# Rebalanced LoRA pipeline: three transpose banks, both down-projection accumulators packed in one PSUM tensor, A gather shared by Pool and Vector, PE warm-up, reordered engine loops

A Trainium2 kernel in raw Bass, reviewed for correctness before it was run.

## The reference

~~~python
import numpy as np
import jax
import jax.numpy as jnp
def _softmax(x, axis=-1):
    return jax.nn.softmax(x, axis=axis)
def _gelu(x):
    return jax.nn.gelu(x, approximate=True)
def _silu(x):
    return jax.nn.silu(x)
def _sigmoid(x):
    return jax.nn.sigmoid(x)
def _layernorm(x, axis=-1, eps=1e-05):
    m = jnp.mean(x, axis=axis, keepdims=True)
    v = jnp.var(x, axis=axis, keepdims=True)
    return (x - m) / jnp.sqrt(v + eps)
def _scatter_add(tgt, idx, src, axis=0):
    return tgt.at[idx].add(src)
def _segment_sum(src, seg, n):
    return jax.ops.segment_sum(src, seg, n)
kernel_name = 'mk_cond_resid_d1_seqx_r4_3d6235'
def setup_inputs(seed: int=0):
    np.random.seed(seed)
    _w = jnp.asarray
    def _rec_inputs():
        import jax
        import jax.numpy as jnp
        _rk = jax.random.key(seed)
        x = -0.000125 + 0.9999 * jax.random.normal(jax.random.fold_in(_rk, 1), (64, 64, 1024), jnp.float32)
        _lenS = 64 - jax.random.randint(jax.random.fold_in(_rk, 7), (64,), 0, max(1, 64 // 4) + 1, jnp.int32)
        _lenS2 = 64 - jax.random.randint(jax.random.fold_in(_rk, 8), (64,), 0, max(1, 64 // 4) + 1, jnp.int32)
        itok_B_3_7 = jax.random.randint(jax.random.fold_in(_rk, 11), (64,), 3, 8, jnp.int32)
        return (x, itok_B_3_7)
    x, itok_B_3_7 = _rec_inputs()
    def _L0_cond_setup():
        import jax, jax.numpy as jnp
        import numpy as np
        RANK = 16
        ALPHA = 16.0
        SCALING = ALPHA / RANK
        N_ADAPTERS = 8
        IN_F = 1024
        OUT_F = 1024
        BATCH = 4
        SEQ = 512
        key = jax.random.key(seed)
        kx, ka, kb, ki = jax.random.split(key, 4)
        x = jax.random.normal(kx, (BATCH, SEQ, IN_F), dtype=jnp.float32)
        A = jax.random.normal(ka, (N_ADAPTERS, OUT_F, RANK), dtype=jnp.float32) * 0.02
        B = jax.random.normal(kb, (N_ADAPTERS, RANK, IN_F), dtype=jnp.float32) * 0.02
        adapter_ids = jax.random.randint(ki, (BATCH,), 0, N_ADAPTERS, dtype=jnp.int32)
        return {'x': x, 'A': A, 'B': B, 'adapter_ids': adapter_ids}
    _L0_cond_all = _L0_cond_setup()
    _L0_cond_in = {k: v for k, v in _L0_cond_all.items() if k in ('A', 'B')}
    del _L0_cond_all
    return {'x': x, 'itok_B_3_7': itok_B_3_7, 'L0_cond_A': _L0_cond_in['A'], 'L0_cond_B': _L0_cond_in['B']}
def reference(x, itok_B_3_7, L0_cond_A, L0_cond_B):
    import jax
    import jax.numpy as jnp
    def _L0_cond_ref(x, A, B, adapter_ids):
        import jax, jax.numpy as jnp
        import numpy as np
        RANK = 16
        ALPHA = 16.0
        SCALING = ALPHA / RANK
        N_ADAPTERS = 8
        IN_F = 1024
        OUT_F = 1024
        BATCH = 4
        SEQ = 512
        B_sel = B[adapter_ids]
        A_sel = A[adapter_ids]
        Bx = jnp.einsum('bni,bri->bnr', x, B_sel)
        out = jnp.einsum('bnr,bor->bno', Bx, A_sel)
        return out * SCALING
    x = x + _L0_cond_ref(x, L0_cond_A, L0_cond_B, itok_B_3_7)
    return x
_drawn_inputs = setup_inputs
def setup_inputs(seed=0):
    import zlib
    import numpy as np
    out = dict(_drawn_inputs(seed))
    spreads = {}
    factors = {}
    for name, (base, spread) in spreads.items():
        noise = np.random.default_rng([zlib.crc32(name.encode()), seed]).standard_normal(out[name].shape)
        drawn = base * np.exp(spread * noise) if base else spread * noise
        out[name] = jnp.asarray(drawn.astype(out[name].dtype))
    for name, factor in factors.items():
        out[name] = (out[name] * factor).astype(out[name].dtype)
    return out
~~~

## The kernel before

This version passed the check below.

~~~python
from contextlib import ExitStack
import numpy as np
import concourse.bass as bass
from concourse import mybir
def lora_kernel(nc: bass.Bass, x: bass.AP, ids: bass.AP, a_in: bass.AP, b_in: bass.AP, out: bass.AP):
    F32, F32R, I32 = mybir.dt.float32, mybir.dt.float32r, mybir.dt.int32
    ALU = mybir.AluOpType
    SEQS, SEQ, D = x.shape
    ADAPTERS, RANK, _ = b_in.shape
    P = 128
    CHUNKS = D // P
    PER_TILE = P // SEQ
    DUO_SEQS = 2 * PER_TILE
    DUOS = SEQS // DUO_SEQS
    TILES = 2 * DUOS
    BANK = 512
    HALF = CHUNKS // 2
    HALVES = D // BANK
    J = BANK // P
    QUAD = 2 * RANK
    K_UP = 4 * RANK
    UNITS = 4
    B_UNITS = 2
    A_BANKS = 4
    A_BY_ACT = (1, 3, 5, 7)
    A_BY_DVE = (0, 2, 4, 6)
    B_HOME, A_HOME, PARTS_HOME = TILES - 1, TILES - 2, TILES - 6
    B_OWN = CHUNKS * RANK
    rows = x.rearrange("s t d -> (s t) d").rearrange("(n p) d -> p n d", p=P)
    out_rows = out.rearrange("s t d -> (s t) d").rearrange("(n p) d -> p n d", p=P)
    LOADS = [(0, 1), (1, 2)] + [(t, t + 2) for t in range(2, TILES, 2)]
    LOAD_OF = {tile: n for n, (first, end) in enumerate(LOADS) for tile in range(first, end)}
    ctx = ExitStack()
    with ctx:
        def sb(name, shape, dt=F32):
            return ctx.enter_context(nc.sbuf_tensor(name, shape, dt))
        def pb(name, shape):
            return ctx.enter_context(nc.psum_tensor(name, shape, F32))
        def sem(name):
            return ctx.enter_context(nc.semaphore(name))
        x_all = sb("x_all", [P, TILES, D])
        id_row = sb("id_row", [1, SEQS], I32)
        b_table = sb("b_table", [P, ADAPTERS * B_OWN])
        a_table = sb("a_table", [P, ADAPTERS * BANK], F32R)
        ident = sb("ident", [P, P])
        x_t = [sb(f"x_t{i}", [P, CHUNKS, 2, P]) for i in range(2)]
        b_duo = [sb(f"b_duo{i}", [P, DUO_SEQS, CHUNKS, QUAD]) for i in range(2)]
        bx_parts = [sb(f"bx_parts{i}", [P, DUO_SEQS, P], F32R) for i in range(2)]
        a_duo = [sb(f"a_duo{i}", [P, DUO_SEQS, BANK], F32R) for i in range(2)]
        b_nat = x_all[:, B_HOME, :]
        a_nat = x_all[:, A_HOME, :].rearrange("p (a h j r) -> p a h j r", a=ADAPTERS, h=HALVES, j=J)
        a_parts = (x_all[:, PARTS_HOME:A_HOME, :].rearrange("p n d -> p (n d)")
                   .rearrange("p (a j h e t r) -> p a j h e t r", a=ADAPTERS, j=J, h=HALVES, e=2, t=2))
        t_bank = [pb(f"t_bank{i}", [P, BANK]) for i in range(2)]
        bx_bank = [pb(f"bx_bank{i}", [P, BANK]) for i in range(2)]
        y_banks = [pb(f"y_banks{i}", [P, D]) for i in range(2)]
        ids_loaded = sem("ids_loaded")
        a_loaded = sem("a_loaded")
        b_loaded = sem("b_loaded")
        x_loaded = [sem(f"x_loaded{n}") for n in range(len(LOADS))]
        stored = sem("stored")
        ident_steps = sem("ident_steps")
        parts_zeroed = sem("parts_zeroed")
        a_high_act = sem("a_high_act")
        a_high_dve = sem("a_high_dve")
        a_rest_dve = sem("a_rest_dve")
        a_rest_act = sem("a_rest_act")
        t_filled = sem("t_filled")
        t_copied = sem("t_copied")
        a_filled = sem("a_filled")
        a_copied_act = sem("a_copied_act")
        a_copied_dve = sem("a_copied_dve")
        a_gathered = sem("a_gathered")
        b_gathered = sem("b_gathered")
        bx_done = sem("bx_done")
        high_done = sem("high_done")
        rest_done = sem("rest_done")
        parts_done = sem("parts_done")
        y_filled = sem("y_filled")
        y_drained = sem("y_drained")
        block = ctx.enter_context(nc.Block())
        def a_bank(a):
            half = a % A_BANKS // 2
            return y_banks[a % 2][:, half * BANK:(half + 1) * BANK]
        def a_part(h, copy, part):
            return a_parts[:, :, :, h, copy, part, :]
        def a_rounded(h, copy, part):
            return a_part(h, copy, part).bitcast(F32R)
        def a_row(a):
            return a_table[:, a * BANK:(a + 1) * BANK]
        def own_tokens(duo, first_row, end_row):
            blocks = (bx_parts[duo % 2][first_row:end_row, :, :]
                      .rearrange("k (t s) (b n) -> k t (s b) n", t=2, b=PER_TILE))
            return blocks[:, :, 0::PER_TILE + 1, :]
        @block.sync
        def _(sp):
            sp.dma_start(a_nat.rearrange("p a h j r -> p a (h j r)"),
                         a_in.rearrange("a (p h j) r -> p a (h j r)", h=HALVES, j=J)).then_inc(a_loaded, 16)
            for n, (first, end) in enumerate(LOADS):
                if end > PARTS_HOME:
                    sp.wait_ge(a_filled, ADAPTERS)
                sp.dma_start(x_all[:, first:end, :], rows[:, first:end, :]).then_inc(x_loaded[n], 16)
            for tile in range(TILES):
                sp.wait_ge(y_drained, tile + 1)
                sp.dma_start(out_rows[:, tile, :], x_all[:, tile, :]).then_inc(stored, 16)
            sp.wait_ge(stored, 16 * TILES)
        @block.gpsimd
        def _(pool):
            nc.gpsimd.memset(ident[:, :], 0.0).then_inc(ident_steps, 1)
            pool.wait_ge(ident_steps, 1)
            nc.gpsimd.affine_select(out=ident[:, :], in_=ident[:, :], compare_op=ALU.not_equal, fill=1.0,
                                    base=0, pattern=[[-1, P]], channel_multiplier=1).then_inc(ident_steps, 1)
            for i in range(2):
                nc.gpsimd.memset(bx_parts[i][:, :, :].bitcast(F32), 0.0).then_inc(parts_zeroed, 1)
            pool.wait_ge(ids_loaded, 16)
            def adapters_of(duo):
                return nc.values_load_multi_w_load_instructions(
                    id_row[0:1, duo * DUO_SEQS:(duo + 1) * DUO_SEQS], engines=[pool.engine],
                    min_val=0, max_val=ADAPTERS - 1,
                    skip_runtime_bounds_check_because="the ids are indices of the adapters")[1]
            def gather_b(duo, adapters):
                if duo >= 2:
                    pool.wait_ge(bx_done, duo - 1)
                    pool.wait_ge(parts_done, duo - 1)
                for k in range(DUO_SEQS):
                    last = nc.gpsimd.tensor_copy(b_duo[duo % 2][:, k, :, :].rearrange("p c (e r) -> p c e r", e=2),
                                                 b_table[:, bass.ds(adapters[k] * B_OWN, B_OWN)]
                                                 .rearrange("p (c r) -> p c r", c=CHUNKS).unsqueeze(2)
                                                 .to_broadcast([P, CHUNKS, 2, RANK]))
                last.then_inc(b_gathered, 1)
            def gather_a(duo, adapters):
                if duo >= 2:
                    pool.wait_ge(y_filled, 2 * (duo - 1))
                    pool.wait_ge(parts_done, duo)
                for k in range(DUO_SEQS):
                    last = nc.gpsimd.tensor_copy(a_duo[duo % 2][:, k, :],
                                                 a_table[:, bass.ds(adapters[k] * BANK, BANK)])
                last.then_inc(a_gathered, 1)
            def double_parts(duo):
                pool.wait_ge(rest_done, duo + 1)
                pool.wait_ge(a_gathered, duo + 1)
                nc.gpsimd.tensor_copy(own_tokens(duo, K_UP, 2 * K_UP),
                                      own_tokens(duo, 0, K_UP)).then_inc(parts_done, 1)
            pool.wait_ge(t_copied, B_UNITS)
            here = adapters_of(0)
            gather_b(0, here)
            for duo in range(DUOS):
                if duo + 1 < DUOS:
                    after = adapters_of(duo + 1)
                    gather_b(duo + 1, after)
                if duo == 0:
                    pool.wait_ge(a_copied_act, len(A_BY_ACT))
                    pool.wait_ge(a_copied_dve, len(A_BY_DVE))
                gather_a(duo, here)
                double_parts(duo)
                here = after
        @block.tensor
        def _(pe):
            pe.wait_ge(ident_steps, 2)
            pe.wait_ge(b_loaded, 16)
            for unit in range(B_UNITS):
                for c in range(HALF):
                    last = nc.tensor.transpose(t_bank[unit][:, c * P:(c + 1) * P],
                                               b_nat[:, (unit * HALF + c) * P:(unit * HALF + c + 1) * P], ident[:, :])
                last.then_inc(t_filled, 1)
            def a_unit(a):
                if a == 0:
                    pe.wait_ge(a_high_act, HALVES)
                    pe.wait_ge(a_rest_act, 1)
                    pe.wait_ge(a_rest_dve, HALVES + 1)
                before = a - A_BANKS
                if before in A_BY_ACT:
                    pe.wait_ge(a_copied_act, A_BY_ACT.index(before) + 1)
                if before in A_BY_DVE:
                    pe.wait_ge(a_copied_dve, A_BY_DVE.index(before) + 1)
                filled = a_bank(a).rearrange("k (p j) -> k p j", j=J)
                for j in range(J):
                    part_rows = a_parts[:, a, j, :, :, :, :].rearrange("p h e t r -> p (h e t r)")
                    last = nc.tensor.transpose(filled[:, :, j], part_rows, ident[:, :])
                last.then_inc(a_filled, 1)
            def transpose_unit(duo, unit):
                tile, half = unit // 2, unit % 2
                pe.wait_ge(x_loaded[LOAD_OF[2 * duo + tile]], 16)
                pe.wait_ge(t_copied, B_UNITS + UNITS * duo + unit - 1)
                for c in range(HALF):
                    at = (half * HALF + c) * P
                    last = nc.tensor.transpose(t_bank[unit % 2][:, c * P:(c + 1) * P],
                                               x_all[:, 2 * duo + tile, at:at + P], ident[:, :])
                last.then_inc(t_filled, 1)
            def down(duo, first, end):
                if first == 0:
                    pe.wait_ge(b_gathered, duo + 1)
                    if duo >= 2:
                        pe.wait_ge(rest_done, duo - 1)
                pe.wait_ge(t_copied, B_UNITS + UNITS * duo + (3 if end <= HALF else 4))
                for c in range(first, end):
                    for k in range(DUO_SEQS):
                        tile, s = k // PER_TILE, k % PER_TILE
                        last = nc.tensor.matmul(bx_bank[duo % 2][k * QUAD:(k + 1) * QUAD, 0:SEQ],
                                                b_duo[duo % 2][:, k, c, :],
                                                x_t[duo % 2][:, c, tile, s * SEQ:(s + 1) * SEQ],
                                                start=(c == 0), stop=(c == CHUNKS - 1))
                if end == CHUNKS:
                    last.then_inc(bx_done, 1)
            def up(duo):
                pe.wait_ge(a_gathered, duo + 1)
                pe.wait_ge(parts_done, duo + 1)
                for tile in range(2):
                    if duo == 0:
                        pe.wait_ge(a_copied_act, len(A_BY_ACT))
                        pe.wait_ge(a_copied_dve, len(A_BY_DVE))
                    else:
                        pe.wait_ge(y_drained, 2 * (duo - 1) + tile + 1)
                    for s in range(PER_TILE):
                        for h in range(HALVES):
                            ranks = slice(h * K_UP, (h + 1) * K_UP)
                            k = tile * PER_TILE + s
                            last = nc.tensor.matmul(y_banks[tile][:, h * BANK:(h + 1) * BANK],
                                                    bx_parts[duo % 2][ranks, k, :], a_duo[duo % 2][ranks, k, :],
                                                    start=(s == 0), stop=(s == PER_TILE - 1))
                    last.then_inc(y_filled, 1)
            transpose_unit(0, 0)
            transpose_unit(0, 1)
            for a in range(A_BANKS):
                a_unit(a)
            transpose_unit(0, 2)
            transpose_unit(0, 3)
            for a in range(A_BANKS, ADAPTERS):
                a_unit(a)
            for duo in range(DUOS):
                if duo + 1 < DUOS:
                    transpose_unit(duo + 1, 0)
                    transpose_unit(duo + 1, 1)
                down(duo, 0, HALF)
                if duo + 1 < DUOS:
                    transpose_unit(duo + 1, 2)
                    transpose_unit(duo + 1, 3)
                down(duo, HALF, CHUNKS)
                if duo:
                    up(duo - 1)
            up(DUOS - 1)
        @block.scalar
        def _(act):
            act.dma_start(b_nat, b_in.rearrange("a r i -> (a r) i")).then_inc(b_loaded, 16)
            act.dma_start(id_row[:, :], ids.rearrange("(o s) -> o s", o=1)).then_inc(ids_loaded, 16)
            act.wait_ge(a_loaded, 16)
            for h in range(HALVES):
                nc.scalar.copy(a_rounded(h, 1, 0), a_nat[:, :, h, :, :]).then_inc(a_high_act, 1)
            act.wait_ge(a_rest_dve, 1)
            nc.scalar.copy(a_rounded(0, 1, 1), a_part(0, 0, 1)).then_inc(a_rest_act, 1)
            for unit in range(B_UNITS):
                act.wait_ge(t_filled, unit + 1)
                nc.scalar.copy(
                    b_table[:, :].rearrange("p (a c r) -> p c a r", a=ADAPTERS, c=CHUNKS)
                    [:, unit * HALF:(unit + 1) * HALF],
                    t_bank[unit][:, :].rearrange("p (c a r) -> p c a r", c=HALF, a=ADAPTERS)).then_inc(t_copied, 1)
            def copy_x(duo, unit):
                tile, half = unit // 2, unit % 2
                act.wait_ge(t_filled, B_UNITS + UNITS * duo + unit + 1)
                nc.scalar.copy(x_t[duo % 2][:, half * HALF:(half + 1) * HALF, tile, :],
                               t_bank[unit % 2][:, :].rearrange("p (c n) -> p c n", c=HALF)).then_inc(t_copied, 1)
            def copy_a(a):
                act.wait_ge(a_filled, a + 1)
                nc.scalar.copy(a_row(a), a_bank(a)).then_inc(a_copied_act, 1)
            def split_high(duo):
                act.wait_ge(bx_done, duo + 1)
                if duo < 2:
                    act.wait_ge(parts_zeroed, duo + 1)
                else:
                    act.wait_ge(y_filled, 2 * (duo - 1))
                for k in range(DUO_SEQS):
                    s = k % PER_TILE
                    last = nc.scalar.copy(bx_parts[duo % 2][0:QUAD, k, s * SEQ:(s + 1) * SEQ],
                                          bx_bank[duo % 2][k * QUAD:(k + 1) * QUAD, 0:SEQ])
                last.then_inc(high_done, 1)
            copy_x(0, 0)
            copy_x(0, 1)
            copy_a(A_BY_ACT[0])
            copy_a(A_BY_ACT[1])
            copy_x(0, 2)
            copy_x(0, 3)
            copy_a(A_BY_ACT[2])
            copy_a(A_BY_ACT[3])
            for duo in range(DUOS):
                if duo + 1 < DUOS:
                    for unit in range(UNITS):
                        copy_x(duo + 1, unit)
                split_high(duo)
        @block.vector
        def _(dve):
            dve.wait_ge(a_loaded, 16)
            for h in range(HALVES):
                nc.vector.tensor_copy(a_rounded(h, 0, 0), a_nat[:, :, h, :, :]).then_inc(a_high_dve, 1)
            for h in range(HALVES):
                dve.wait_ge(a_high_dve, h + 1)
                nc.vector.tensor_tensor(a_rounded(h, 0, 1), a_nat[:, :, h, :, :], a_part(h, 0, 0),
                                        ALU.subtract).then_inc(a_rest_dve, 1)
            dve.wait_ge(a_rest_dve, HALVES)
            nc.vector.tensor_copy(a_rounded(1, 1, 1), a_part(1, 0, 1)).then_inc(a_rest_dve, 1)
            for a in A_BY_DVE:
                dve.wait_ge(a_filled, a + 1)
                nc.vector.tensor_copy(a_row(a), a_bank(a)).then_inc(a_copied_dve, 1)
            def split_rest(duo):
                dve.wait_ge(high_done, duo + 1)
                for k in range(DUO_SEQS):
                    s = k % PER_TILE
                    cols = slice(s * SEQ, (s + 1) * SEQ)
                    last = nc.vector.tensor_tensor(bx_parts[duo % 2][QUAD:K_UP, k, cols],
                                                   bx_bank[duo % 2][k * QUAD:(k + 1) * QUAD, 0:SEQ],
                                                   bx_parts[duo % 2][0:QUAD, k, cols], ALU.subtract)
                last.then_inc(rest_done, 1)
            def add_x(duo, tile):
                dve.wait_ge(y_filled, 2 * duo + tile + 1)
                here = x_all[:, 2 * duo + tile, :].rearrange("n (p h j) -> n p h j", h=HALVES, j=J)
                product = y_banks[tile][:, :].rearrange("n (h p j) -> n p h j", h=HALVES, j=J)
                nc.vector.tensor_tensor(here, product, here, ALU.add).then_inc(y_drained, 1)
            split_rest(0)
            for duo in range(1, DUOS):
                add_x(duo - 1, 0)
                split_rest(duo)
                add_x(duo - 1, 1)
            add_x(DUOS - 1, 0)
            add_x(DUOS - 1, 1)
def kernel(x, itok_B_3_7, L0_cond_A, L0_cond_B):
    import concourse.bacc as bacc
    from concourse.bass_utils import run_bass_kernel_spmd
    nc = bacc.Bacc("TRN2", target_bir_lowering=False, num_devices=1)
    arrays, args = {}, []
    for name, a in (("x", x), ("ids", itok_B_3_7), ("A", L0_cond_A), ("B", L0_cond_B)):
        a = np.ascontiguousarray(a)
        arrays[f"in_{name}"] = a
        args.append(nc.dram_tensor(f"in_{name}", a.shape, mybir.dt.from_np(a.dtype), kind="ExternalInput").ap())
    out = nc.dram_tensor("out_y", x.shape, mybir.dt.float32, kind="ExternalOutput").ap()
    lora_kernel(nc, *args, out)
    return run_bass_kernel_spmd(nc, [arrays], core_ids=[0]).results[0]["out_y"]
~~~

## The change

The change aims to keep TensorE fed. A third transpose bank lets PE run further ahead of the ScalarE copies, and the bank it needs is freed by packing the two alternating down-projection results into one PSUM tensor. The A gather is split, with three sequences on Pool and one on Vector, and Pool gathers B two duos ahead. Dummy transposes are meant to warm the PE clock while the first loads arrive, and ScalarE serves the B table before its share of the A split.

~~~diff
--- before.py
+++ after.py
@@ -23,10 +23,13 @@
     B_UNITS = 2
     A_BANKS = 4
     A_BY_ACT = (1, 3, 5, 7)
     A_BY_DVE = (0, 2, 4, 6)
+    OWN_BY_POOL, OWN_BY_DVE = (0, 1, 2), 3
     B_HOME, A_HOME, PARTS_HOME = TILES - 1, TILES - 2, TILES - 6
     B_OWN = CHUNKS * RANK
+    WARM_UPS = 24
+    T_BANKS = 3
     rows = x.rearrange("s t d -> (s t) d").rearrange("(n p) d -> p n d", p=P)
     out_rows = out.rearrange("s t d -> (s t) d").rearrange("(n p) d -> p n d", p=P)
     LOADS = [(0, 1), (1, 2)] + [(t, t + 2) for t in range(2, TILES, 2)]
     LOAD_OF = {tile: n for n, (first, end) in enumerate(LOADS) for tile in range(first, end)}
@@ -50,10 +53,10 @@
         b_nat = x_all[:, B_HOME, :]
         a_nat = x_all[:, A_HOME, :].rearrange("p (a h j r) -> p a h j r", a=ADAPTERS, h=HALVES, j=J)
         a_parts = (x_all[:, PARTS_HOME:A_HOME, :].rearrange("p n d -> p (n d)")
                    .rearrange("p (a j h e t r) -> p a j h e t r", a=ADAPTERS, j=J, h=HALVES, e=2, t=2))
-        t_bank = [pb(f"t_bank{i}", [P, BANK]) for i in range(2)]
-        bx_bank = [pb(f"bx_bank{i}", [P, BANK]) for i in range(2)]
+        t_bank = [pb(f"t_bank{i}", [P, BANK]) for i in range(T_BANKS)]
+        bx_bank = pb("bx_bank", [P, 2, SEQ])
         y_banks = [pb(f"y_banks{i}", [P, D]) for i in range(2)]
         ids_loaded = sem("ids_loaded")
         a_loaded = sem("a_loaded")
         b_loaded = sem("b_loaded")
@@ -69,9 +72,10 @@
         t_copied = sem("t_copied")
         a_filled = sem("a_filled")
         a_copied_act = sem("a_copied_act")
         a_copied_dve = sem("a_copied_dve")
-        a_gathered = sem("a_gathered")
+        a_gathered_pool = sem("a_gathered_pool")
+        a_gathered_dve = sem("a_gathered_dve")
         b_gathered = sem("b_gathered")
         bx_done = sem("bx_done")
         high_done = sem("high_done")
         rest_done = sem("rest_done")
@@ -87,8 +91,14 @@
         def a_rounded(h, copy, part):
             return a_part(h, copy, part).bitcast(F32R)
         def a_row(a):
             return a_table[:, a * BANK:(a + 1) * BANK]
+        def own_bx(duo, k):
+            return bx_bank[k * QUAD:(k + 1) * QUAD, duo % 2, :]
+        def adapters_of(engine, first, end):
+            return nc.values_load_multi_w_load_instructions(
+                id_row[0:1, first:end], engines=[engine.engine], min_val=0, max_val=ADAPTERS - 1,
+                skip_runtime_bounds_check_because="the ids are indices of the adapters")[1]
         def own_tokens(duo, first_row, end_row):
             blocks = (bx_parts[duo % 2][first_row:end_row, :, :]
                       .rearrange("k (t s) (b n) -> k t (s b) n", t=2, b=PER_TILE))
             return blocks[:, :, 0::PER_TILE + 1, :]
@@ -112,52 +122,48 @@
                                     base=0, pattern=[[-1, P]], channel_multiplier=1).then_inc(ident_steps, 1)
             for i in range(2):
                 nc.gpsimd.memset(bx_parts[i][:, :, :].bitcast(F32), 0.0).then_inc(parts_zeroed, 1)
             pool.wait_ge(ids_loaded, 16)
-            def adapters_of(duo):
-                return nc.values_load_multi_w_load_instructions(
-                    id_row[0:1, duo * DUO_SEQS:(duo + 1) * DUO_SEQS], engines=[pool.engine],
-                    min_val=0, max_val=ADAPTERS - 1,
-                    skip_runtime_bounds_check_because="the ids are indices of the adapters")[1]
-            def gather_b(duo, adapters):
+            def gather_b(duo):
+                adapters = adapters_of(pool, duo * DUO_SEQS, (duo + 1) * DUO_SEQS)
                 if duo >= 2:
                     pool.wait_ge(bx_done, duo - 1)
-                    pool.wait_ge(parts_done, duo - 1)
                 for k in range(DUO_SEQS):
                     last = nc.gpsimd.tensor_copy(b_duo[duo % 2][:, k, :, :].rearrange("p c (e r) -> p c e r", e=2),
                                                  b_table[:, bass.ds(adapters[k] * B_OWN, B_OWN)]
                                                  .rearrange("p (c r) -> p c r", c=CHUNKS).unsqueeze(2)
                                                  .to_broadcast([P, CHUNKS, 2, RANK]))
                 last.then_inc(b_gathered, 1)
+                return adapters
             def gather_a(duo, adapters):
                 if duo >= 2:
                     pool.wait_ge(y_filled, 2 * (duo - 1))
-                    pool.wait_ge(parts_done, duo)
-                for k in range(DUO_SEQS):
+                for k in OWN_BY_POOL:
                     last = nc.gpsimd.tensor_copy(a_duo[duo % 2][:, k, :],
                                                  a_table[:, bass.ds(adapters[k] * BANK, BANK)])
-                last.then_inc(a_gathered, 1)
+                last.then_inc(a_gathered_pool, 1)
             def double_parts(duo):
                 pool.wait_ge(rest_done, duo + 1)
-                pool.wait_ge(a_gathered, duo + 1)
                 nc.gpsimd.tensor_copy(own_tokens(duo, K_UP, 2 * K_UP),
                                       own_tokens(duo, 0, K_UP)).then_inc(parts_done, 1)
             pool.wait_ge(t_copied, B_UNITS)
-            here = adapters_of(0)
-            gather_b(0, here)
+            here = gather_b(0)
+            after = gather_b(1)
+            pool.wait_ge(a_copied_act, len(A_BY_ACT))
+            pool.wait_ge(a_copied_dve, len(A_BY_DVE))
+            gather_a(0, here)
             for duo in range(DUOS):
+                here = after
+                if duo + 2 < DUOS:
+                    after = gather_b(duo + 2)
+                double_parts(duo)
                 if duo + 1 < DUOS:
-                    after = adapters_of(duo + 1)
-                    gather_b(duo + 1, after)
-                if duo == 0:
-                    pool.wait_ge(a_copied_act, len(A_BY_ACT))
-                    pool.wait_ge(a_copied_dve, len(A_BY_DVE))
-                gather_a(duo, here)
-                double_parts(duo)
-                here = after
+                    gather_a(duo + 1, here)
         @block.tensor
         def _(pe):
             pe.wait_ge(ident_steps, 2)
+            for _ in range(WARM_UPS):
+                nc.tensor.transpose(t_bank[0][:, 0:P], ident[:, :], ident[:, :])
             pe.wait_ge(b_loaded, 16)
             for unit in range(B_UNITS):
                 for c in range(HALF):
                     last = nc.tensor.transpose(t_bank[unit][:, c * P:(c + 1) * P],
@@ -179,32 +185,32 @@
                     last = nc.tensor.transpose(filled[:, :, j], part_rows, ident[:, :])
                 last.then_inc(a_filled, 1)
             def transpose_unit(duo, unit):
                 tile, half = unit // 2, unit % 2
+                filled = B_UNITS + UNITS * duo + unit
                 pe.wait_ge(x_loaded[LOAD_OF[2 * duo + tile]], 16)
-                pe.wait_ge(t_copied, B_UNITS + UNITS * duo + unit - 1)
+                if filled >= T_BANKS:
+                    pe.wait_ge(t_copied, filled - T_BANKS + 1)
                 for c in range(HALF):
                     at = (half * HALF + c) * P
-                    last = nc.tensor.transpose(t_bank[unit % 2][:, c * P:(c + 1) * P],
+                    last = nc.tensor.transpose(t_bank[filled % T_BANKS][:, c * P:(c + 1) * P],
                                                x_all[:, 2 * duo + tile, at:at + P], ident[:, :])
                 last.then_inc(t_filled, 1)
-            def down(duo, first, end):
-                if first == 0:
-                    pe.wait_ge(b_gathered, duo + 1)
-                    if duo >= 2:
-                        pe.wait_ge(rest_done, duo - 1)
-                pe.wait_ge(t_copied, B_UNITS + UNITS * duo + (3 if end <= HALF else 4))
-                for c in range(first, end):
+            def down(duo):
+                pe.wait_ge(b_gathered, duo + 1)
+                if duo >= 2:
+                    pe.wait_ge(rest_done, duo - 1)
+                pe.wait_ge(t_copied, B_UNITS + UNITS * (duo + 1))
+                for c in range(CHUNKS):
                     for k in range(DUO_SEQS):
                         tile, s = k // PER_TILE, k % PER_TILE
-                        last = nc.tensor.matmul(bx_bank[duo % 2][k * QUAD:(k + 1) * QUAD, 0:SEQ],
-                                                b_duo[duo % 2][:, k, c, :],
+                        last = nc.tensor.matmul(own_bx(duo, k), b_duo[duo % 2][:, k, c, :],
                                                 x_t[duo % 2][:, c, tile, s * SEQ:(s + 1) * SEQ],
                                                 start=(c == 0), stop=(c == CHUNKS - 1))
-                if end == CHUNKS:
-                    last.then_inc(bx_done, 1)
+                last.then_inc(bx_done, 1)
             def up(duo):
-                pe.wait_ge(a_gathered, duo + 1)
+                pe.wait_ge(a_gathered_pool, duo + 1)
+                pe.wait_ge(a_gathered_dve, duo + 1)
                 pe.wait_ge(parts_done, duo + 1)
                 for tile in range(2):
                     if duo == 0:
                         pe.wait_ge(a_copied_act, len(A_BY_ACT))
@@ -228,38 +234,35 @@
             for a in range(A_BANKS, ADAPTERS):
                 a_unit(a)
             for duo in range(DUOS):
                 if duo + 1 < DUOS:
-                    transpose_unit(duo + 1, 0)
-                    transpose_unit(duo + 1, 1)
-                down(duo, 0, HALF)
-                if duo + 1 < DUOS:
-                    transpose_unit(duo + 1, 2)
-                    transpose_unit(duo + 1, 3)
-                down(duo, HALF, CHUNKS)
+                    for unit in range(UNITS):
+                        transpose_unit(duo + 1, unit)
+                down(duo)
                 if duo:
                     up(duo - 1)
             up(DUOS - 1)
         @block.scalar
         def _(act):
             act.dma_start(b_nat, b_in.rearrange("a r i -> (a r) i")).then_inc(b_loaded, 16)
             act.dma_start(id_row[:, :], ids.rearrange("(o s) -> o s", o=1)).then_inc(ids_loaded, 16)
-            act.wait_ge(a_loaded, 16)
-            for h in range(HALVES):
-                nc.scalar.copy(a_rounded(h, 1, 0), a_nat[:, :, h, :, :]).then_inc(a_high_act, 1)
-            act.wait_ge(a_rest_dve, 1)
-            nc.scalar.copy(a_rounded(0, 1, 1), a_part(0, 0, 1)).then_inc(a_rest_act, 1)
             for unit in range(B_UNITS):
                 act.wait_ge(t_filled, unit + 1)
                 nc.scalar.copy(
                     b_table[:, :].rearrange("p (a c r) -> p c a r", a=ADAPTERS, c=CHUNKS)
                     [:, unit * HALF:(unit + 1) * HALF],
                     t_bank[unit][:, :].rearrange("p (c a r) -> p c a r", c=HALF, a=ADAPTERS)).then_inc(t_copied, 1)
+            act.wait_ge(a_loaded, 16)
+            for h in range(HALVES):
+                nc.scalar.copy(a_rounded(h, 1, 0), a_nat[:, :, h, :, :]).then_inc(a_high_act, 1)
+            act.wait_ge(a_rest_dve, 1)
+            nc.scalar.copy(a_rounded(0, 1, 1), a_part(0, 0, 1)).then_inc(a_rest_act, 1)
             def copy_x(duo, unit):
                 tile, half = unit // 2, unit % 2
                 act.wait_ge(t_filled, B_UNITS + UNITS * duo + unit + 1)
                 nc.scalar.copy(x_t[duo % 2][:, half * HALF:(half + 1) * HALF, tile, :],
-                               t_bank[unit % 2][:, :].rearrange("p (c n) -> p c n", c=HALF)).then_inc(t_copied, 1)
+                               t_bank[(B_UNITS + UNITS * duo + unit) % T_BANKS][:, :]
+                               .rearrange("p (c n) -> p c n", c=HALF)).then_inc(t_copied, 1)
             def copy_a(a):
                 act.wait_ge(a_filled, a + 1)
                 nc.scalar.copy(a_row(a), a_bank(a)).then_inc(a_copied_act, 1)
             def split_high(duo):
@@ -270,9 +273,9 @@
                     act.wait_ge(y_filled, 2 * (duo - 1))
                 for k in range(DUO_SEQS):
                     s = k % PER_TILE
                     last = nc.scalar.copy(bx_parts[duo % 2][0:QUAD, k, s * SEQ:(s + 1) * SEQ],
-                                          bx_bank[duo % 2][k * QUAD:(k + 1) * QUAD, 0:SEQ])
+                                          own_bx(duo, k))
                 last.then_inc(high_done, 1)
             copy_x(0, 0)
             copy_x(0, 1)
             copy_a(A_BY_ACT[0])
@@ -305,21 +308,34 @@
                 for k in range(DUO_SEQS):
                     s = k % PER_TILE
                     cols = slice(s * SEQ, (s + 1) * SEQ)
                     last = nc.vector.tensor_tensor(bx_parts[duo % 2][QUAD:K_UP, k, cols],
-                                                   bx_bank[duo % 2][k * QUAD:(k + 1) * QUAD, 0:SEQ],
+                                                   own_bx(duo, k),
                                                    bx_parts[duo % 2][0:QUAD, k, cols], ALU.subtract)
                 last.then_inc(rest_done, 1)
             def add_x(duo, tile):
                 dve.wait_ge(y_filled, 2 * duo + tile + 1)
                 here = x_all[:, 2 * duo + tile, :].rearrange("n (p h j) -> n p h j", h=HALVES, j=J)
                 product = y_banks[tile][:, :].rearrange("n (h p j) -> n p h j", h=HALVES, j=J)
                 nc.vector.tensor_tensor(here, product, here, ALU.add).then_inc(y_drained, 1)
-            split_rest(0)
-            for duo in range(1, DUOS):
-                add_x(duo - 1, 0)
+            def gather_a(duo):
+                k = duo * DUO_SEQS + OWN_BY_DVE
+                adapter = adapters_of(dve, k, k + 1)[0]
+                if duo >= 2:
+                    dve.wait_ge(y_filled, 2 * (duo - 1))
+                nc.vector.tensor_copy(a_duo[duo % 2][:, OWN_BY_DVE, :],
+                                      a_table[:, bass.ds(adapter * BANK, BANK)]).then_inc(a_gathered_dve, 1)
+            dve.wait_ge(ids_loaded, 16)
+            dve.wait_ge(a_copied_act, len(A_BY_ACT))
+            dve.wait_ge(a_copied_dve, len(A_BY_DVE))
+            gather_a(0)
+            for duo in range(DUOS):
                 split_rest(duo)
-                add_x(duo - 1, 1)
+                for tile in range(2):
+                    if duo:
+                        add_x(duo - 1, tile)
+                if duo + 1 < DUOS:
+                    gather_a(duo + 1)
             add_x(DUOS - 1, 0)
             add_x(DUOS - 1, 1)
 def kernel(x, itok_B_3_7, L0_cond_A, L0_cond_B):
     import concourse.bacc as bacc
~~~

## The check

The check is the build for the chip, then a run in the instruction-level simulator with its race detector on. The run must end, and the outputs must be finite and agree with the reference within bounds. The ways it can end:

A. it passes
B. a data race: two accesses to the same memory (SBUF, PSUM or DRAM) that nothing orders, a PSUM bank conflict among them
C. a semaphore race: a wait that different increments can meet, or an increment or clear that is not ordered with a wait and can change what the wait sees
D. deadlock or hang: instructions wait on each other for ever, whether the build finds the cycle, the simulator stops, or the run times out
E. NaN or inf turns up in an output or on the way
F. wrong values: finite, but they differ from the reference by more than the check allows
G. a read of memory that was never written or still holds another tile's data, or an access out of bounds
H. the build refuses the kernel: no space, an operand or instruction that the hardware rules do not allow, or a check of the builder such as low-precision accumulation
I. the chip stops the program with an error

## The review, before the run

Sizes: 16 duos of 4 sequences, 32 tiles, `QUAD` 32, `UNITS` 4, `B_UNITS` 2.

**t_bank, three deep.** Fill number f is `B_UNITS + UNITS * duo + unit` and uses bank f % 3. PE waits `t_copied >= f - 2`, so fill f-3 has been copied. Fill 2 goes to untouched bank 2; fill 3 waits for the first B copy. `copy_x` uses the same index. The warm-up transposes write `t_bank[0]` before the B transposes on the same engine, and nobody reads before `t_filled`. Safe.

**x_t.** `down` waits `t_copied >= 2 + 4 * (duo + 1)`, which covers all four units. Overwriting for duo+1 follows transposes that PE issues after `down(duo-1)`. Safe.

**b_duo.** `gather_b(duo)` waits `bx_done >= duo-1`, so `down(duo-2)` is finished. The dropped `parts_done` wait protected no shared bytes. Safe.

**a_duo.** Pool writes k = 0..2 and Vector k = 3. Both wait `y_filled >= 2 * (duo - 1)`, and `up` waits for both new semaphores. Each has one incrementing engine and 16 increments. `a_table` reads follow both `a_copied` waits, and Vector's id loads follow `ids_loaded`. Safe.

**bx_parts.** `split_high` waits for `up(duo-2)`; `split_rest` and `double_parts` chain from it. Safe.

**Liveness.** Pool runs `gather_b(duo+2)`, `double_parts(duo)`, `gather_a(duo+1)`. These need `down(duo)`, `split_rest(duo)` and `up(duo-1)`, none of which needs a later Pool step. On Vector, `split_rest(duo)` before `add_x(duo-1)` is consistent with PE running `down(duo)` before `up(duo-1)`. ScalarE taking B first does not depend on A. `y_drained` still reaches 32 in tile order. No cycle found.

**Numerics.** Each k owns one 32-partition quadrant. `start=(c == 0)` clears bits for the other parity's columns too, but that group has already finished and its data stays. Sums are right if nothing collides.

**bx_bank: least trust.** The old code had two full-bank tensors. The new one is `bx_bank = pb("bx_bank", [P, 2, SEQ])`: 512 bytes per partition, both parities in one bank. `own_bx` selects columns 0–63 or 64–127 of the same quadrants. The wait in `down` is still `pe.wait_ge(rest_done, duo - 1)` and only for `duo >= 2`. That protects reuse of the same columns, not the bank.

Take duo 0 and 1. `down(1)` has no `rest_done` wait. Its `b_gathered >= 2` comes from a Pool gather issued before `double_parts(0)`. Its preceding `transpose_unit(2, 3)` has f = 13 and waits `t_copied >= 11`. That is `copy_x(2, 0)`, which ScalarE runs after `split_high(0)`, so the ScalarE read is ordered by accident. Vector's `split_rest(0)` waits only for `high_done`, and no path from it reaches `down(1)`. PE can write columns 64–127 while Vector reads columns 0–63 of the same quadrants.

The same holds in steady state: before `down(d+1)`, `up(d-1)` proves only `split_rest(d-1)`. At the tail, `down(15)` has no transposes in front, so even `split_high(14)` is unordered; it follows `copy_x(15, 3)`, the very copy that releases `down(15)`. ScalarE's `split_high(d)` and Vector's `split_rest(d-1)` may also read the bank together.

The Trainium skill's PSUM page says a PE write and an engine read in one bank and quadrant collide even at disjoint columns, and must be guarded by semaphores per bank. The bytes are disjoint, so a byte-only detector would accept this; one that follows banks reports it. `pe.wait_ge(rest_done, duo)` in `down` would close it.

**Space.** Three banks, 512 bytes and four banks fit. If the allocator did not round `bx_bank` up to a bank, `y_banks[0]` would start at byte 6656 and its first 512-column output would straddle a bank, so a refusal is a smaller possibility.

Chances: A 31%, B 52%, C 3%, D 3%, E 1%, F 2%, G 1%, H 6%, I 1%.

Forecast: B

## The result

The version failed with a data race.

~~~text
PsumBankConflict: PSUM bank conflict (core 0): PE WRITE(bx_bank) and the earlier DVE READ(bx_bank) both use PSUM bank 3, partitions 0-31, and nothing orders them: the earlier instruction is DVE instruction #11 and engine PE is only synchronized with DVE instructions through #7. Two engines may not access one 2048-byte PSUM bank within the same 32-partition quadrant at the same time, reads included and whether or not their bytes overlap (here partitions 0-31 on DVE and 0-31 on PE): the bank is one single-ported RAM per partition and the hardware does not arbitrate. On trn2 the NEFF runs to completion and NRT reports TRAINIUM_NC_ERROR_TYPE_PSUM_COLLISION (NRT_EXEC_COMPLETED_WITH_ERR, code 1004), a colliding read can return corrupted data and a colliding Activation or DVE write is mostly dropped; measured for every pairing of a PE write, an Activation read or write and a DVE read or write in one block, clean across quadrants and across banks. Order the two with a semaphore wait, or put them on different banks. (neuron-cc's scheduler fences such pairs, in a pass concourse does not run; Tile serializes the accesses to each PSUM bank.)
Prior Instruction I-2643 : DVE TensorTensor wait:S[high_done]>=1 out=[dt.float32r@bx_parts0_set+16384:[[512, 32], [1, 64]]] in=[dt.float32@bx_bank_set:[[128, 32], [1, 64]], dt.float32r@bx_parts0_set:[[512, 32], [1, 64]]] op=AluOpType.subtract 
Current Instruction I-1321 :  PE Matmult wait:S[t_copied]>=10 out=[dt.float32@bx_bank_set+64:[[128, 32], [1, 64]]] in=[dt.float32@x_t1_set:[[2048, 128], [1, 64]], dt.float32@b_duo1_set:[[1024, 128], [1, 32]]] start_tensor_calc=True stop_tensor_calc=False tile_size=(128, 32) tile_position=(0, 0) 
~~~

## The repair

A later version passed the same check. Against the failing version:

~~~diff
--- before.py
+++ after.py
@@ -55,7 +55,7 @@
         a_parts = (x_all[:, PARTS_HOME:A_HOME, :].rearrange("p n d -> p (n d)")
                    .rearrange("p (a j h e t r) -> p a j h e t r", a=ADAPTERS, j=J, h=HALVES, e=2, t=2))
         t_bank = [pb(f"t_bank{i}", [P, BANK]) for i in range(T_BANKS)]
-        bx_bank = pb("bx_bank", [P, 2, SEQ])
+        bx_bank = pb("bx_bank", [P, BANK])
         y_banks = [pb(f"y_banks{i}", [P, D]) for i in range(2)]
         ids_loaded = sem("ids_loaded")
         a_loaded = sem("a_loaded")
@@ -93,7 +93,8 @@
         def a_row(a):
             return a_table[:, a * BANK:(a + 1) * BANK]
         def own_bx(duo, k):
-            return bx_bank[k * QUAD:(k + 1) * QUAD, duo % 2, :]
+            bank = t_bank[(B_UNITS + UNITS * duo + 1) % T_BANKS] if duo == DUOS - 1 else bx_bank
+            return bank[k * QUAD:(k + 1) * QUAD, 0:SEQ]
         def adapters_of(engine, first, end):
             return nc.values_load_multi_w_load_instructions(
                 id_row[0:1, first:end], engines=[engine.engine], min_val=0, max_val=ADAPTERS - 1,
@@ -135,6 +136,8 @@
                 last.then_inc(b_gathered, 1)
                 return adapters
             def gather_a(duo, adapters):
+                if duo >= 1:
+                    pool.wait_ge(parts_done, duo)
                 if duo >= 2:
                     pool.wait_ge(y_filled, 2 * (duo - 1))
                 for k in OWN_BY_POOL:
@@ -142,6 +145,8 @@
                                                  a_table[:, bass.ds(adapters[k] * BANK, BANK)])
                 last.then_inc(a_gathered_pool, 1)
             def double_parts(duo):
+                pool.wait_ge(a_gathered_pool, duo + 1)
+                pool.wait_ge(b_gathered, min(duo + 3, DUOS))
                 pool.wait_ge(rest_done, duo + 1)
                 nc.gpsimd.tensor_copy(own_tokens(duo, K_UP, 2 * K_UP),
                                       own_tokens(duo, 0, K_UP)).then_inc(parts_done, 1)
@@ -197,8 +202,8 @@
                 last.then_inc(t_filled, 1)
             def down(duo):
                 pe.wait_ge(b_gathered, duo + 1)
-                if duo >= 2:
-                    pe.wait_ge(rest_done, duo - 1)
+                if 1 <= duo < DUOS - 1:
+                    pe.wait_ge(rest_done, duo)
                 pe.wait_ge(t_copied, B_UNITS + UNITS * (duo + 1))
                 for c in range(CHUNKS):
                     for k in range(DUO_SEQS):
~~~

## Which parts matter

Each of these was run through the same check:

- only the part of the repair at lines 58 to 58 (from `bx_bank = pb("bx_bank", [P, 2, SEQ])`) of the failing version: was refused by the build ("IndexError: too many indices for AP: access pattern is 2-dimensional, but 3 were indexed /   line 161, in lora_kernel: @block.tensor /   line 240, in _: down(duo)")
- only the part of the repair at lines 96 to 96 (from `return bx_bank[k * QUAD:(k + 1) * QUAD, duo % 2, :]`) of the failing version: was refused by the build ("IndexError: slice (Some(0), Some(64), None) for dimension 1 is out of range [0, 2] for [128, 2, 64] /   line 162, in lora_kernel: @block.tensor /   line 241, in _: down(duo)")
- only the part of the repair at lines 200 to 201 (from `if duo >= 2:`) of the failing version: failed with a data race ("RaceCondition: Serialization hazard (Pool instruction with Q7 core 4 writing SBUF partitions 64-79 then Pool instruction with Q7 core 0 writing SBUF partitions 64-79): the earlier instruction is Pool instruction #24 and engine Pool is only synchronized with Pool instructions through #13 when the current instruction issues; two Q7 cores both reading, or both writing, the same 16 SBUF partitions at the same time can corrupt data and hang the Pool engine (seen on trn2 hardware). Make the Pool engine wait for the earlier instruction's completion before it is")
- the repair without its part at lines 58 to 58 (from `bx_bank = pb("bx_bank", [P, 2, SEQ])`) of the failing version: was refused by the build ("IndexError: slice (Some(0), Some(64), None) for dimension 1 is out of range [0, 2] for [128, 2, 64] /   line 166, in lora_kernel: @block.tensor /   line 245, in _: down(duo)")
- the repair without its part at lines 96 to 96 (from `return bx_bank[k * QUAD:(k + 1) * QUAD, duo % 2, :]`) of the failing version: was refused by the build ("IndexError: too many indices for AP: access pattern is 2-dimensional, but 3 were indexed /   line 165, in lora_kernel: @block.tensor /   line 244, in _: down(duo)")
- the repair without its part at lines 138 to 138 (from `if duo >= 2:`) of the failing version: failed with a data race ("RaceCondition: Serialization hazard (Pool instruction with Q7 core 0 writing SBUF partitions 64-79 then Pool instruction with Q7 core 4 writing SBUF partitions 64-79): the earlier instruction is Pool instruction #25 and engine Pool is only synchronized with Pool instructions through #24 when the current instruction issues; two Q7 cores both reading, or both writing, the same 16 SBUF partitions at the same time can corrupt data and hang the Pool engine (seen on trn2 hardware). Make the Pool engine wait for the earlier instruction's completion before it is")

## Why

**The fault.** `bx_bank = pb("bx_bank", [P, 2, SEQ])` replaced two full-bank tensors. `own_bx` picks `duo % 2` inside it, so both parities lie in PSUM bank 3, 64 columns apart, in the same quadrant for each k. `down` kept the old wait, `if duo >= 2:` with `pe.wait_ge(rest_done, duo - 1)`. That wait protects reuse of the same columns two duos later. It does not keep the next duo's write away from this duo's read.

**The message.** The PE matmul waits `t_copied>=10`, reads `b_duo1` and `x_t1`, and writes `bx_bank_set+64` with `start_tensor_calc=True` on partitions 0-31. Since 2 + 4 * 2 = 10, it is `down(1)`, c = 0, k = 0.

The Vector instruction waits `high_done>=1` and writes `bx_parts0` at partition 32 (16384 / 512), column 0. That is `split_rest(0)`, k = 0.

Count Vector's compute instructions from 1: two copies, two subtracts and one copy (1–5), the `a_row` copies for a = 0, 2, 4, 6 (6–9), `gather_a(0)` (10), then `split_rest(0)` k = 0 at #11. PE's last Vector wait before `down(1)` is in `a_unit(6)`, where `before` is 2 and `a_copied_dve` must reach 2. That is #7, as reported. ScalarE's `split_high(0)` was ordered only because `copy_x(2, 0)` follows it.

**The repair of this fault.** `if 1 <= duo < DUOS - 1:` with `pe.wait_ge(rest_done, duo)` makes PE wait for `split_rest(duo-1)`. That in turn follows `split_high(duo-1)`, so both readers are done. This is real ordering, not a silenced check. With it alone, the run no longer reported this conflict and stopped on another race.

It skips duo 15. There the new `own_bx` uses `t_bank[63 % 3]`, bank 0, whose last fill has been copied once `t_copied` reaches 66. Without that move, `down(15)` on the shared bank would be unordered with `split_high(14)` and `split_rest(14)`. No run isolates this: the run of the wait alone stopped earlier. The `[P, BANK]` shape and the new `own_bx` go together, since either without the other is an IndexError. Keeping the packed tensor and waiting `rest_done >= duo` for every duo should also clear this conflict (not run).

**A second fault in the same version.** `double_parts` reads partitions 0–63 and writes 64–127, so Q7 core 0 writes 64–79. The gathers have core 4 write those partitions. The old code had Pool wait on itself through `a_gathered` and `parts_done`, and the change dropped those waits.

With only the PE wait repaired, the tool reports #24 (core 4) against core 0, synchronized through #13. Code order gives the last copy of `gather_b(2)` as 19 and the last of `gather_b(0)` as 8. An offset of five, whose origin the code does not show, makes these 24 and 13. The same offset puts `double_parts(0)` at #25, the number given when the `parts_done` wait in `gather_a` is left out. That wait is therefore needed.

The two waits that the repair adds to `double_parts` were not run separately. By reading, `b_gathered` covers duos 0–13. For duos 14 and 15 `gather_a` is the last Pool gather, so `a_gathered_pool` is needed. None of the Pool waits bears on the PSUM message.

## On a chip

Yes, if the two overlap in time: the Trainium skill's "PSUM — Partial Sum Buffer" page reports a TensorE write beside a VectorE access in one bank and quadrant ending with status 1004 even at disjoint columns, with colliding reads mostly returning wrong data. Here that would corrupt the remainder that `split_rest` computes. How often the overlap happens at this kernel's timing is not shown.

## The review in hindsight

The review was right on letter, place and pair: PE in `down(1)` against Vector in `split_rest(0)`. The deciding step was to treat the old `rest_done` wait as protection of columns rather than of the bank, and then to search every other wait in front of `down(1)` for a path from Vector.

It has a real flaw on Pool. It wrote "The dropped `parts_done` wait protected no shared bytes. Safe." and passed `a_duo` without naming the `parts_done` wait dropped from `gather_a`. That assumed consecutive Pool instructions need no order when their bytes differ. The Trainium skill's "GPSIMD Engine Reference" page says the Q7 cores are not synchronised between instructions. The code shows `double_parts` copying `own_tokens(duo, 0, K_UP)` to `own_tokens(duo, K_UP, 2 * K_UP)`, a shift across cores. The old Pool-on-Pool waits around it were a sign that they served that order.

So its one-line cure addresses the reported conflict but does not make the version pass: with the repair's form of that wait alone, the check still ended in a Pool race.

## What to carry to other kernels

When two accumulators that had a PSUM bank each are packed into one bank, redo every wait by bank and quadrant: a wait that guarded reuse two trips later must now guard the next trip, the last trip included unless its accumulator is moved to another bank. When waits of an engine on its own semaphores are removed, ask what they ordered before calling them redundant. On Pool, an instruction whose output lies in other 16-partition groups than its input can have a different Q7 core write those partitions than an unshifted instruction does, and the checker wants it ordered against Pool instructions in which another core writes the same 16 partitions, even when the bytes differ.
